# A change to a kernel

A Trainium2 kernel in raw Bass. Each change is traced through the code before it is run; then its result is given, and at the end why.

## The inputs

From the reference program:

~~~python
kernel_name = 'mk_decoder_preln_d1_seqx_r4_682b52'
~~~

The reference program's inputs, by name, type and shape:

~~~text
x: float32 [8, 512, 256]
ctx_1024: float32 [8, 64, 256]
mask_BxSxS2_if1: int32 [8, 512, 64]
L0_attn_w_qkv: float32 [768, 256]
L0_attn_w_out: float32 [256, 256]
L0_xattn_Wq: float32 [256, 256]
L0_xattn_bq: float32 [256]
L0_xattn_Wk: float32 [256, 256]
L0_xattn_bk: float32 [256]
L0_xattn_Wv: float32 [256, 256]
L0_xattn_bv: float32 [256]
L0_xattn_Wo: float32 [256, 256]
L0_xattn_bo: float32 [256]
L0_ffn_Wqkv: float32 [768, 256]
L0_ffn_bqkv: float32 [768]
L0_ffn_Wo: float32 [256, 256]
L0_ffn_bo: float32 [256]
L0_ffn_g1: float32 [256]
L0_ffn_be1: float32 [256]
L0_ffn_g2: float32 [256]
L0_ffn_be2: float32 [256]
L0_ffn_Wg: float32 [8, 256]
L0_ffn_W1: float32 [8, 256, 1024]
L0_ffn_b1: float32 [8, 1024]
L0_ffn_W2: float32 [8, 1024, 256]
L0_ffn_b2: float32 [8, 256]
~~~

## The kernel

This version passes the check below. Parts that the changes do not touch are left out, as marked.

~~~python
from contextlib import ExitStack
from itertools import islice
import concourse.bass as bass
from concourse import mybir
F32 = mybir.dt.float32
BF16 = mybir.dt.bfloat16
I32 = mybir.dt.int32
U32 = mybir.dt.uint32
ALU = mybir.AluOpType
ACT = mybir.ActivationFunctionType
AX = mybir.AxisListType
P = 128
B, S, D = 8, 512, 256
KD = D // P
TILES = S // P
# ... lines 16 to 33 left out
    def __init__(self, ctx, nc, name, per, ahead=0):
        self.sem = ctx.enter_context(nc.semaphore(name))
        self.per, self.ahead = per, ahead
    def count(self, n, k):
        return n * self.per + (k + self.ahead)
# ... lines 39 to 61 left out
CROSS_FILLS = ["s3", "oT0", "oT1", "out0", "out1", "xT2_0", "xT2_1", "q2_0", "q2_1", "shiftT2", "out2_0", "out2_1"]
FRONT_FILLS = ["xT0", "xT1", "q0", "k0", "q1", "k1"]
FILLS = ["s3", "oT0", "oT1", "out0", "out1", "v0", "v1", "xT2_0", "xT2_1", "q2_0", "q2_1", "vg", "shiftT", "ctxT",
# ... lines 65 to 67 left out
CROSS_MAX, WINDOW_MAX = 2 * TILES, 30
EARLY_MAX = 4
EARLY_BEFORE_S2 = min(EARLY_MAX, 1)
SCORE_MAX = CROSS_MAX + WINDOW_MAX
BEFORE_S3, BEFORE_HEADS, BEFORE_OUT0, BEFORE_OUT1, BEFORE_V0, BEFORE_V1, BEFORE_Q0, BEFORE_Q1, BEFORE_VG = 6, 8, 10, 12, 14, 16, 18, 20, 22
CROSS_EXP, WINDOW_EXP = PAIRS, 9 * GROUPS
CROSS_SUMS, WINDOW_SUMS = KD, GROUPS
# ... lines 75 to 78 left out
def attention_program(nc, t, mem, later_loads):
    ctx = ExitStack()
    with ctx:
        def sb(name, shape, dt=F32):
            return ctx.enter_context(nc.sbuf_tensor(name, shape, dt))
        def signal(name, per, ahead=0):
            return Signal(ctx, nc, name, per, ahead)
        def cross_signal(name, per, ahead=0):
            return Signal(ctx, nc, name, per, ahead - per)
        identf = sb("identf", [P, P])
        ident = sb("ident", [P, P], BF16)
# ... lines 90 to 94 left out
        w_qkv = sb("w_qkv", [P, KD, 3 * D])
# ... lines 96 to 118 left out
        xT = sb("xT", [P, KD, S])
# ... lines 120 to 125 left out
        top = sb("top", [P, TILES, HEADS])
        top_prefix = sb("top_prefix", [P, 2, HEADS])
        top2 = sb("top2", [P, TILES, HEADS])
        shift = sb("shift", [P, TILES, P], BF16)
        shiftT = sb("shiftT", [P, S], BF16)
        shift2, shiftT2 = shift, shiftT
        probs = sb("probs", [P, 2, GROUP_COLS])
        rden = sb("rden", [P, S])
        sums = sb("sums", [P, 2, S])
# ... lines 135 to 137 left out
        oT = sb("oT", [P, KD, S])
# ... lines 139 to 153 left out
        ps_max = mem["ps_a"]
        ps_exp = mem["ps_b"]
        ps_out = mem["ps_c"]
        ps_work = mem["ps_d"]
        first_loaded = signal("first_loaded", 0)
        consts_loaded = signal("consts_loaded", 0)
        consts_set = signal("consts_set", 0)
# ... lines 161 to 175 left out
        work_full = signal("work_full", len(FILLS), len(FRONT_FILLS) - len(CROSS_FILLS))
        xT_ready = signal("xT_ready", KD)
# ... lines 178 to 184 left out
        v_ready = signal("v_ready", 2)
        vprefix_ready = signal("vprefix_ready", 1)
        max_full = signal("max_full", SCORE_MAX, EARLY_MAX - CROSS_MAX)
        max_free = signal("max_free", SCORE_MAX, 2 + EARLY_MAX - CROSS_MAX)
        top_joined = signal("top_joined", 1)
        shift_hi = signal("shift_hi", 1)
        shift_ready = signal("shift_ready", 1)
        shiftT_ready = signal("shiftT_ready", 1)
# ... lines 193 to 196 left out
        exp_full = signal("exp_full", CROSS_EXP + WINDOW_EXP, -CROSS_EXP)
        exp_done = signal("exp_done", CROSS_EXP + WINDOW_EXP, 2 - CROSS_EXP)
        probs_cut = signal("probs_cut", 2 * HEADS)
        probs_used = signal("probs_used", CROSS_SUMS + WINDOW_SUMS, 2 - CROSS_SUMS)
# ... lines 201 to 266 left out
        def work_claim(pe, n, name):
            order, j = work_place(n, name)
            if j >= 2:
                pe.wait_ge(*released(n, order[j - 2]))
            elif order is FIRST_FILLS:
                pe.wait_ge(*released(-1, FRONT_FILLS[j - 2]))
            elif order is not FRONT_FILLS:
                pe.wait_ge(*released(n - 1, FILLS[j - 2]))
            return ps_work[:, j % 2, :]
        def work_take(eng, n, name):
            order, j = work_place(n, name)
            if order is FRONT_FILLS:
                filled = j + 1
            elif order is FIRST_FILLS:
                filled = len(FRONT_FILLS) + j + 1
            elif order is CROSS_FILLS:
                filled = work_full.count(n, j + 1 - len(FRONT_FILLS))
            else:
                filled = work_full.count(n, j + 1)
            eng.wait_ge(work_full.sem, filled)
            return ps_work[:, j % 2, :]
        with nc.Block() as block:
# ... lines 289 to 529 left out
                def shift_parts(n, tops, out, hi, ready):
                    nc.vector.tensor_scalar(out[:, :, 0:HEADS], tops[:, :, :], -1.0, None,
                                            ALU.mult).then_inc(hi.sem, 1)
                    dve.wait_ge(hi.sem, hi.count(n, 1))
                    nc.vector.scalar_tensor_tensor(out[:, :, HEADS:2 * HEADS], tops[:, :, :], -1.0,
                                                   out[:, :, 0:HEADS], ALU.mult, ALU.subtract
                                                   ).then_inc(ready.sem, 1)
# ... lines 537 to 671 left out
                def exps(n, user, fills):
                    for f, (lo, width) in fills:
                        act.wait_ge(exp_full.sem, exp_full.count(n, f + 1))
                        nc.scalar.activation(probs[:, user % 2, lo:lo + width], ps_exp[:, f % 2, 0:width],
                                             ACT.Exp).then_inc(exp_done.sem, 1)
# ... lines 677 to 686 left out
                def values(n, i):
                    copy_out(n, f"v{i}", v_ready, lambda ps: [
                        (v_ones[:, 2 * i:2 * i + 2, :, 0:HD], ps.rearrange("p (c h w) -> p c h w", c=2, w=HD))])
# ... lines 690 to 787 left out
            def _(pe):
# ... lines 789 to 803 left out
                def values(n, i):
                    ps = work_claim(pe, n, f"v{i}")
                    for c in (2 * i, 2 * i + 1):
                        for k in range(KD):
                            mm = nc.tensor.matmul(ps[:, (c % 2) * D:(c % 2 + 1) * D], xT[:, k, c * P:(c + 1) * P],
                                                  w_qkv[:, k, 2 * D:3 * D], start=(k == 0 and c % 2 == 0),
                                                  stop=(k == KD - 1), skip_group_check=True)
                    mm.then_inc(work_full.sem, 1)
# ... lines 812 to 842 left out
                def shift_transposes(n, name, src, ready):
                    ps = work_claim(pe, n, name)
                    pe.wait_ge(ready.sem, ready.count(n, 1))
                    for c in range(TILES):
                        mm = nc.tensor.transpose(ps.bitcast(BF16)[:, c * P:(c + 1) * P], src[:, c, :], ident[:, :])
                    mm.then_inc(work_full.sem, 1)
# ... lines 849 to 932 left out
                def source_keys(n):
                    ps = work_claim(pe, n, "k2")
                    pe.wait_ge(ctxT_ready.sem, ctxT_ready.count(n, 1))
                    for tile in range(KD):
                        for k in range(KD):
                            mm = nc.tensor.matmul(ps[:, tile * CTX:(tile + 1) * CTX], w_k2[:, k, tile * P:(tile + 1) * P],
                                                  ctxT[:, k, 0, :], start=(tile == 0 and k == 0), stop=(k == KD - 1),
                                                  skip_group_check=True)
# ... lines 941 to 961 left out
                def context_scores(n, tile, query_tiles):
# ... lines 963 to 965 left out
                    for c in query_tiles:
# ... lines 967 to 973 left out
                        for j in range(8):
                            mm = nc.tensor.matmul(ps[:, j * CTX:(j + 1) * CTX], q2_rows[0:SPLIT_ROWS, 8 * tile + j, c * P:(c + 1) * P],
                                                  k2_rows[0:SPLIT_ROWS, 8 * tile + j, :], start=False, stop=True,
                                                  skip_group_check=True)
# ... lines 978 to 1007 left out
                def iteration(n, window=True, cross=True, last=False):
                    def maxima(lo, hi):
                        if window:
                            for f in range(max(lo, EARLY_MAX), hi):
                                window_scores(n, f)
# ... lines 1013 to 1132 left out
E, DF = 8, 1024
KF = DF // P
MH, MD = 4, 64
M_SCALE = MD ** -0.5
POS = 16
# ... lines 1138 to 1152 stand in the diff
        "token0": ([P, TILES], F32, "c_token0"),
        "tile_rows": ([P, 64], F32, "c_tile_rows"),
# ... lines 1155 to 1161 stand in the diff
    for name, (shape, dt, src) in shapes.items():
# ... lines 1163 to 1169 stand in the diff
        else:
            loads.append((tensor[:, :], t[src]))
    return consts, loads
def mixing_program(nc, t, mem, consts, keep):
    ctx = ExitStack()
    with ctx:
        def sb(name, shape, dt=F32):
            return ctx.enter_context(nc.sbuf_tensor(name, shape, dt))
        def signal(name, per, ahead=0):
# ... lines 1179 to 1188 stand in the diff
        x_in = sb("m_x_in", [P, TILES, D])
        stats = sb("m_stats", [P, TILES, 6])
# ... lines 1191 to 1196 left out
        rstd1 = sb("m_rstd1", [P, TILES])
        xn = sb("m_xn", [P, TILES, D])
# ... lines 1199 to 1211 stand in the diff
        yT = oT
        best = sb("m_best", [P, TILES])
# ... lines 1214 to 1216 left out
        chosen = sb("m_chosen", [P, TILES, E], BF16)
# ... lines 1218 to 1221 left out
        next_row = sb("m_next_row", [P, 2, E])
# ... lines 1223 to 1232 left out
        row_b = sb("m_row_b", [P, TABLE])
        row_f = sb("m_row_f", [P, TABLE])
# ... lines 1235 to 1241 stand in the diff
        ln_stats = signal("m_ln_stats", TILES)
        ln_moments = signal("m_ln_moments", TILES)
# ... lines 1244 to 1252 left out
        y_ready = route_signal("m_y_ready", TILES)
# ... lines 1254 to 1271 stand in the diff
        is_best_ready = route_signal("m_is_best_ready", 1)
# ... lines 1273 to 1278 left out
        next_row_ready = route_signal("m_next_row_ready", 1, 1)
        place_ready = route_signal("m_place_ready", 1, 1)
# ... lines 1281 to 1289 left out
        sp_passed = signal("m_waits_passed_sync", 0)
# ... lines 1291 to 1299 stand in the diff
            if isinstance(n, int) and n == 0:
                j = MIX_WORK.index(name)
                return MIX_WORK, j, j % 2
            order = ROUTE_FILLS if isinstance(n, int) and n == NGROUPS else MIX_FILLS
            j = order.index(name)
            return order, j, (j + len(MIX_WORK)) % 2
        def work_claim(pe, n, name):
            order, j, bank = work_place(n, name)
            if j >= 2:
                pe.wait_ge(*released(n, order[j - 2]))
            elif order is not MIX_WORK:
                pe.wait_ge(*released(n - 1, MIX_FILLS[j - 2]))
            return ps_work[:, bank, :]
        def work_take(eng, n, name):
# ... lines 1314 to 1319 stand in the diff
                def load_x(m):
# ... lines 1321 to 1340 left out
                    load_rows(n)
# ... lines 1342 to 1348 stand in the diff
                with sp.Fori(1, NGROUPS - 1) as n:
# ... lines 1350 to 1357 left out
            @block.gpsimd
# ... lines 1359 to 1375 stand in the diff
                def bias(n):
                    pool.wait_ge(ln_done.sem, ln_done.count(n, TILES))
                    nc.gpsimd.tensor_tensor(xnb[:, :, :], xn[:, :, :], b_o[:, :].unsqueeze(1).broadcast_to([P, TILES, D]),
                                            ALU.add).then_inc(xnb_ready.sem, 1)
# ... lines 1380 to 1410 left out
            def _(dve):
                def ln_statistics(m):
                    dve.wait_ge(x_loaded.sem, x_loaded.count(m, 16 * B))
                    layernorm_statistics(nc, dve, x_in, stats, moments, passed, ln_stats, ln_moments, m)
                def ln_apply(m):
# ... lines 1416 to 1446 stand in the diff
                        ps = work_take(dve, n, f"out{i}")
                        nc.vector.tensor_tensor(mixed[:, 2 * i:2 * i + 2, :], ps.rearrange("p (c d) -> p c d", c=2),
                                                xnb[:, 2 * i:2 * i + 2, :], ALU.add).then_inc(mixed_ready.sem, 1)
                    dve.wait_ge(mixed_ready.sem, mixed_ready.count(n, 2))
# ... lines 1451 to 1462 left out
                def choose(n):
                    wide = [P, TILES, E]
# ... lines 1465 to 1467 left out
                    nc.vector.tensor_tensor(is_best[:, :, :], ps, best[:, :].unsqueeze(2).broadcast_to(wide),
                                            ALU.is_equal).then_inc(is_best_ready.sem, 1)
                    dve.wait_ge(is_best_ready.sem, is_best_ready.count(n, 1))
                    nc.vector.tensor_tensor(order[:, :, :], is_best[:, :, :], descending[:, :].unsqueeze(1).broadcast_to(wide),
                                            ALU.mult).then_inc(order_ready.sem, 1)
                    dve.wait_ge(order_ready.sem, order_ready.count(n, 1))
                    nc.vector.tensor_reduce(first[:, :], order[:, :, :], AX.X, ALU.max).then_inc(first_ready.sem, 1)
                    dve.wait_ge(first_ready.sem, first_ready.count(n, 1))
                    nc.vector.tensor_tensor(chosen[:, :, :], order[:, :, :], first[:, :].unsqueeze(2).broadcast_to(wide),
# ... lines 1477 to 1488 stand in the diff
                    dve.wait_ge(own_place_ready.sem, own_place_ready.count(n, 1))
                    nc.vector.tensor_reduce(slot_f[:, :], own_place[:, :, :], AX.X, ALU.add).then_inc(slot_f_ready.sem, 1)
                    dve.wait_ge(slot_f_ready.sem, slot_f_ready.count(n, 1))
                    nc.vector.tensor_copy(slot[:, :], slot_f[:, :]).then_inc(slot_ready.sem, 1)
                    dve.wait_ge(next_row_ready.sem, next_row_ready.count(n, 1))
# ... lines 1494 to 1519 stand in the diff
                        nonlocal done
                        done += 1
                        instruction.then_inc(tables.sem, 1)
                        dve.wait_ge(tables.sem, done)
                    dve.wait_ge(next_row_kept.sem, NGROUPS + 1)
                    nc.vector.tensor_copy(filler_row[:, :], next_row[:, 0, :]).then_inc(tables.sem, 1)
                    then(nc.vector.tensor_tensor(counts[:, :], next_row[:, 0, :], region0[:, :], ALU.subtract))
                    wide = [P, E, 64]
# ... lines 1528 to 1530 left out
                    wide = [P, E, E]
# ... lines 1532 to 1534 left out
                    wide = [P, TABLE, E]
# ... lines 1536 to 1540 left out
                    then(nc.vector.tensor_reduce(step0[:, :], passed_tiles[:, :, :], AX.X, ALU.add))
                    then(nc.vector.tensor_tensor(row_a[:, :], steps[:, :], step0[:, :], ALU.subtract))
                    then(nc.vector.tensor_scalar(row_b[:, :], row_a[:, :], float(P), None, ALU.mult))
                    then(nc.vector.scalar_tensor_tensor(row_f[:, :], expert_f[:, :], float(REGION), row_b[:, :],
# ... lines 1545 to 1553 stand in the diff
                iteration(0, route=False)
                with dve.Fori(1, NGROUPS - 1) as n:
                    iteration(n)
                iteration(NGROUPS - 1, last=True)
                iteration(NGROUPS, work=False)
# ... lines 1559 to 1565 stand in the diff
                            nc.scalar.activation(xT[:, k, :], ps, ACT.Copy).then_inc(xT_ready.sem, 1)
                        for tile in range(KD):
                            ps = work_take(act, n, f"q{tile}")
                            nc.scalar.activation(qT[:, tile, :], ps, ACT.Identity, scale=M_SCALE,
# ... lines 1570 to 1592 stand in the diff
                iteration(NGROUPS, work=False)
            @block.tensor
            def _(pe):
                def features(n):
                    for k in range(KD):
# ... lines 1598 to 1601 left out
                        mm.then_inc(work_full.sem, 1)
                def queries_or_keys(n, tiles):
                    pe.wait_ge(xT_ready.sem, xT_ready.count(n, KD))
                    for j in tiles:
                        ps = work_claim(pe, n, ("q0", "q1", "k0", "k1")[j])
                        for k in range(KD):
# ... lines 1608 to 1667 stand in the diff
                        pe.wait_ge(out_free.sem, out_free.count(n, 2 * i + 2 - TILES))
# ... lines 1669 to 1673 left out
                        mm.then_inc(work_full.sem, 1)
# ... lines 1675 to 1681 left out
                def logits(n):
# ... lines 1683 to 1689 left out
                def ranks(n):
                    ps = work_claim(pe, n, "ranks")
                    pe.wait_ge(chosen_ready.sem, chosen_ready.count(n, 1))
                    nc.tensor.matmul(ps[:, 0:TILES * E], before[:, :], chosen[:, :, :].rearrange("p c e -> p (c e)"),
                                     start=True, stop=False, skip_group_check=True)
                    for c in range(TILES - 1):
                        later = TILES - 1 - c
# ... lines 1697 to 1737 stand in the diff
                with pe.Fori(1, NGROUPS) as n:
                    iteration(n)
                iteration(NGROUPS, work=False)
UNROLL = 4
ROUNDS = STEPS // UNROLL
def expert_program(nc, t, mem, identf, keep):
    ctx = ExitStack()
    with ctx:
        def sb(name, shape, dt=F32):
            return ctx.enter_context(nc.sbuf_tensor(name, shape, dt))
        def signal(name, per, ahead=0):
            return Signal(ctx, nc, name, per, ahead)
# ... lines 1750 to 1754 left out
        row = sb("e_row", [P, UNROLL, ROW])
        token = sb("e_token", [P, UNROLL, 1], U32)
        yT = sb("e_yT", [P, 2, KD * P])
# ... lines 1758 to 1769 left out
        ps_out, ps_yT = mem["ps_c"], mem["ps_d"]
        w1, w2, b1 = keep["w1"], keep["w2"], keep["b1"]
        consts_loaded = signal("e_consts_loaded", 0)
        consts_set = signal("e_consts_set", 0)
        row_loaded = [signal(f"e_row_loaded{u}", 16) for u in range(UNROLL)]
        yT_full = signal("e_yT_full", 1)
        yT_ready = signal("e_yT_ready", 1)
# ... lines 1777 to 1779 left out
        out_full = signal("e_out_full", 1)
# ... lines 1781 to 1958 left out
        mem = {name: ctx.enter_context(nc.psum_tensor(name, [P, 2, 512], F32)) for name in ("ps_a", "ps_b", "ps_c", "ps_d")}
        consts, loads = mixing_constants(ctx, nc, t)
# ... lines 1961 to 1971 left out
    own = np.where(i[None, :] <= i[:, None], 0, NEG)
    previous = np.where(i[None, :] > i[:, None], 0, NEG)
    first = np.where(i[None, :] < PREFIX, 0, previous)
    col = np.arange(D)
    odd = (col % 32) // HD
# ... lines 1977 to 1979 left out
    sel_head = np.zeros((P, MH, P))
# ... lines 1981 to 2033 left out
~~~

## The check

Each version is built for the chip and then run in the instruction-level simulator with its race detector on. The run must end, and the outputs must be finite and agree with the reference within bounds. A version can fail by a data race, a semaphore race, a deadlock, NaN or inf, wrong values, a read of memory that it has not written, or a refusal by the build. The simulator fills memory that was never written with NaN and refuses most reads of bytes that still belong to an earlier tile.

## Change 1, to the kernel above

~~~diff
--- before.py
+++ after.py
@@ -1138,15 +1138,15 @@
 NGROUPS = S // (TILES * POS)
 STEPS = B * S // P + E
 TABLE = STEPS + 2
-ROUTE_FILLS = ["out0", "out1", "yT0", "yT1", "logits", "ranks", "totals"]
-MIX_FILLS = ["xT0", "xT1", "q0", "q1", "out0", "out1", "k0", "k1", "v0", "v1", "yT0", "yT1", "logits",
-             "shiftT", "ranks", "totals"]
+CONSTS_SET = 7
+ROUTE_FILLS = ["out0", "out1", "yT0", "yT1", "logits", "ranks"]
+MIX_FILLS = ["xT0", "xT1", "q0", "q1", "out0", "out1", "k0", "k1", "v0", "v1", "yT0", "yT1", "logits", "ranks"]
+SCORE_ORDER = ((0, 0), (1, 1), (0, 2), (1, 3), (1, 0), (0, 1), (1, 2), (0, 3))
 MIX_WORK = [f for f in MIX_FILLS if f not in ROUTE_FILLS]
 def mixing_constants(ctx, nc, t):
     shapes = {
         "identf": ([P, P], F32, "c_identity"), "ident": ([P, P], BF16, "c_identity16"),
         "mask_pos": ([P, P], BF16, "c_mask_pos"),
-        "sel_head": ([P, MH, P], BF16, "c_sel_head"),
         "before": ([P, P], BF16, "c_before"),
         "descending": ([P, E], F32, "c_descending"),
         "region0": ([P, E], F32, "c_region0"),
@@ -1155,7 +1155,7 @@
         "upto": ([P, E * E], F32, "c_upto"),
         "steps": ([P, TABLE], F32, "c_steps"),
         "w_qkv": ([P, KD, 3 * D], F32, "m_w_qkvT"), "w_o": ([P, KD, D], F32, "m_w_oT"), "w_g": ([P, KD, E], F32, "m_w_gT"),
-        "b_q": ([P, KD], F32, "m_b_q"), "b_k": ([P, KD], F32, "m_b_k"), "b_v": ([P, D], F32, "m_b_v"),
+        "b_q": ([P, KD], F32, "m_b_q"), "b_k": ([P, KD], F32, "m_b_k"), "b_v": ([P, KD], F32, "m_b_v"),
         "b_o": ([P, D], F32, "m_b_o"), "g1": ([P, D], F32, "m_g1"), "be1": ([P, D], F32, "m_be1"),
     }
     consts, loads = {}, []
@@ -1163,7 +1163,9 @@
         tensor = consts[name] = ctx.enter_context(nc.sbuf_tensor("m_" + name, shape, dt))
         if name.startswith("w_"):
             loads.append((tensor[:, :, :], t[src].rearrange("(k p) n -> p k n", p=P)))
-        elif name in ("b_v", "b_o", "g1", "be1"):
+        elif name == "b_v":
+            loads.extend((tensor[:, k:k + 1], t[src][k * P:(k + 1) * P].unsqueeze(1)) for k in range(KD))
+        elif name in ("b_o", "g1", "be1"):
             loads.append((tensor[:, :], t[src].partition_broadcast(P)))
         elif len(shape) == 3:
             loads.append((tensor[:, :, :], t[src]))
@@ -1179,10 +1181,9 @@
             return Signal(ctx, nc, name, per, ahead)
         def route_signal(name, per, ahead=0):
             return Signal(ctx, nc, name, per, ahead - per)
-        (identf, ident, mask_pos, sel_head, before, descending, region0, token0, tile_rows, upto, steps,
+        (identf, ident, mask_pos, before, descending, region0, token0, tile_rows, upto, steps,
          w_qkv, w_o, w_g, b_q, b_k, b_v, b_o, g1, be1) = consts.values()
         ones16 = sb("ones16", [P, P], BF16)
-        ones64 = sb("ones64", [P, MD])
         b_qs = sb("m_b_qs", [P, KD])
         half = sb("m_half", [P, TILES])
         eps = sb("m_eps", [P, TILES])
@@ -1199,13 +1200,13 @@
         xnb = sb("m_xnb", [P, TILES, D])
         xT = sb("m_xT", [P, KD, S])
         qT = sb("m_qT", [P, KD, S])
-        kT = sb("m_kT", [P, MH, S])
+        kT = sb("m_kT", [P, KD, S])
         v = sb("m_v", [P, TILES, D])
-        top = sb("m_top", [P, TILES, MH])
-        shift = sb("m_shift", [P, TILES, P], BF16)
-        shiftT = sb("m_shiftT", [P, S], BF16)
-        probs = sb("m_probs", [P, 2, MH * P])
-        rden = sb("m_rden", [P, 2, D])
+        least = sb("m_least", [P, TILES, MH])
+        probs = sb("m_probs", [P, TILES, MH * P])
+        total = sb("m_total", [P, TILES, MH])
+        scale = sb("m_scale", [P, TILES, MH])
+        probsT = sb("m_probsT", [P, 2, MH * P])
         oT = sb("m_oT", [P, KD, S])
         mixed = sb("m_mixed", [P, TILES, D])
         rows = sb("m_rows", [P, TILES, ROW])
@@ -1235,7 +1236,7 @@
         tile_need = probs[:, 0, :].rearrange("p (e k) -> p e k", e=E)
         gone = probs[:, 1, 0:TABLE * E].rearrange("p (j e) -> p j e", e=E)
         passed_tiles = qT[:, 0, 0:TABLE * E].rearrange("p (j e) -> p j e", e=E)
-        ps_max, ps_exp, ps_out, ps_work = mem["ps_a"], mem["ps_b"], mem["ps_c"], mem["ps_d"]
+        ps_pair, ps_turned, ps_work = (mem["ps_a"], mem["ps_b"]), mem["ps_c"], mem["ps_d"]
         consts_set = signal("m_consts_set", 0)
         x_loaded = signal("m_x_loaded", 16 * B)
         rows_loaded = signal("m_rows_loaded", 16 * B)
@@ -1254,18 +1255,17 @@
         work_full = signal("m_work_full", len(MIX_FILLS), -len(ROUTE_FILLS))
         xT_ready = signal("m_xT_ready", KD)
         q_ready = signal("m_q_ready", KD)
-        k_ready = signal("m_k_ready", MH)
+        k_ready = signal("m_k_ready", KD)
         v_ready = signal("m_v_ready", 2)
-        max_full = signal("m_max_full", TILES)
-        max_free = signal("m_max_free", TILES, 2)
-        shift_hi = signal("m_shift_hi", 1)
-        shift_ready = signal("m_shift_ready", 1)
-        shiftT_ready = signal("m_shiftT_ready", 1)
-        exp_full = signal("m_exp_full", TILES)
-        exp_done = signal("m_exp_done", TILES, 2)
-        probs_used = signal("m_probs_used", TILES, 2)
-        recip_done = signal("m_recip_done", TILES)
-        out_free = signal("m_out_free", TILES, 2)
+        scores_full = signal("m_scores_full", TILES)
+        least_ready = signal("m_least_ready", TILES)
+        exp_done = signal("m_exp_done", TILES)
+        scale_ready = signal("m_scale_ready", TILES)
+        probs_ready = signal("m_probs_ready", TILES)
+        turned = signal("m_turned", TILES, TILES)
+        probsT_ready = signal("m_probsT_ready", TILES, 2)
+        out_full = signal("m_out_full", TILES, 2)
+        out_free = signal("m_out_free", TILES, TILES)
         mixed_ready = route_signal("m_mixed_ready", 2)
         yT_ready = route_signal("m_yT_ready", KD)
         best_ready = route_signal("m_best_ready", 1)
@@ -1291,9 +1291,9 @@
         def released(n, name):
             kind, k = name.rstrip("01"), int(name[-1]) if name[-1] in "01" else 0
             sig, count = {
-                "xT": (xT_ready, k + 1), "q": (q_ready, k + 1), "k": (k_ready, 2 * k + 2), "v": (v_ready, k + 1),
-                "shiftT": (shiftT_ready, 1), "out": (mixed_ready, k + 1), "yT": (yT_ready, k + 1),
-                "logits": (is_best_ready, 1), "ranks": (place_ready, 1), "totals": (next_row_ready, 1),
+                "xT": (xT_ready, k + 1), "q": (q_ready, k + 1), "k": (k_ready, k + 1), "v": (v_ready, k + 1),
+                "out": (mixed_ready, k + 1), "yT": (yT_ready, k + 1),
+                "logits": (is_best_ready, 1), "ranks": (next_row_ready, 1),
             }[kind]
             return sig.sem, sig.count(n, count)
         def work_place(n, name):
@@ -1314,6 +1314,10 @@
             order, j, bank = work_place(n, name)
             eng.wait_ge(work_full.sem, j + 1 if order is MIX_WORK else work_full.count(n, j + 1))
             return ps_work[:, bank, :]
+        def scores_of(c):
+            return ps_pair[c // 2][:, c % 2, :]
+        def output_of(c):
+            return ps_pair[c // 2][:, c % 2, 0:D]
         with nc.Block() as block:
             @block.sync
             def _(sp):
@@ -1342,7 +1346,7 @@
                 load_x(0)
                 sp.dma_start(keep["b1"][:, :], t["e_b1"]).then_inc(weights_loaded.sem, 16)
                 iteration(0, False)
-                sp.wait_ge(consts_set.sem, 9)
+                sp.wait_ge(consts_set.sem, CONSTS_SET)
                 for i in range(1, SPARE_TILES):
                     sp.dma_start(t["sorted"][E * REGION + i * P:E * REGION + (i + 1) * P, :],
                                  filler[:, :]).then_inc(filler_sent.sem, 16)
@@ -1359,17 +1363,14 @@
             def _(pool):
                 nc.gpsimd.memset(half[:, :], -0.5).then_inc(consts_set.sem, 1)
                 nc.gpsimd.memset(eps[:, :], EPS).then_inc(consts_set.sem, 1)
-                nc.gpsimd.memset(shift[:, :, :], 0.0).then_inc(consts_set.sem, 1)
                 nc.gpsimd.memset(ones16[:, :], 1.0).then_inc(consts_set.sem, 1)
-                nc.gpsimd.memset(ones64[:, :], 1.0).then_inc(consts_set.sem, 1)
-                nc.gpsimd.memset(kT[:, :, :], 0.0).then_inc(consts_set.sem, 1)
                 nc.gpsimd.memset(rows[:, :, 2 * D:ROW], 0.0).then_inc(consts_set.sem, 1)
                 nc.gpsimd.memset(filler[:, :], 0.0).then_inc(consts_set.sem, 1)
-                pool.wait_ge(consts_set.sem, 8)
+                pool.wait_ge(consts_set.sem, CONSTS_SET - 2)
                 nc.gpsimd.memset(filler[:, 2 * D:2 * D + 1], NO_TOKEN).then_inc(consts_set.sem, 1)
                 nc.gpsimd.tensor_scalar(b_qs[:, :], b_q[:, :], M_SCALE, None, ALU.mult).then_inc(consts_set.sem, 1)
                 nc.gpsimd.tensor_copy(token[:, :], token0[:, :]).then_inc(token_next.sem, 1)
-                pool.wait_ge(consts_set.sem, 10)
+                pool.wait_ge(consts_set.sem, CONSTS_SET)
                 pool.dma_start(t["sorted"][E * REGION:E * REGION + P, :], filler[:, :]).then_inc(rows_sent.sem, 16)
                 def ln_first(m):
                     layernorm_rstd(nc, pool, moments, veps, eps[:, :], half[:, :], rstd, ln_moments, ln_veps, ln_rstd, m)
@@ -1416,31 +1417,22 @@
                     if not (isinstance(m, int) and m == 0):
                         dve.wait_ge(xnb_ready.sem, xnb_ready.count(m, 0))
                     layernorm_apply(nc, dve, x_in, xn, moments, rstd, ln_rstd, ln_done, m)
-                def values(n):
-                    for i in range(2):
-                        ps = work_take(dve, n, f"v{i}")
-                        nc.vector.tensor_tensor(v[:, 2 * i:2 * i + 2, :], ps.rearrange("p (c d) -> p c d", c=2),
-                                                b_v[:, :].unsqueeze(1).broadcast_to([P, 2, D]),
-                                                ALU.add).then_inc(v_ready.sem, 1)
-                def maxima(n):
-                    for c in range(TILES):
-                        dve.wait_ge(max_full.sem, max_full.count(n, c + 1))
-                        nc.vector.tensor_reduce(top[:, c, :], ps_max[:, c % 2, :].rearrange("p (h k) -> p h k", h=MH),
-                                                AX.X, ALU.max).then_inc(max_free.sem, 1)
-                def shift_parts(n):
-                    dve.wait_ge(max_free.sem, max_free.count(n, TILES))
-                    nc.vector.tensor_scalar(shift[:, :, 0:MH], top[:, :, :], -1.0, None, ALU.mult).then_inc(shift_hi.sem, 1)
-                    dve.wait_ge(shift_hi.sem, shift_hi.count(n, 1))
-                    nc.vector.scalar_tensor_tensor(shift[:, :, MH:2 * MH], top[:, :, :], -1.0, shift[:, :, 0:MH],
-                                                   ALU.mult, ALU.subtract).then_inc(shift_ready.sem, 1)
+                def maxima(n, c):
+                    dve.wait_ge(scores_full.sem, scores_full.count(n, 2 * (c // 2) + 2))
+                    nc.vector.tensor_reduce(least[:, c, :], scores_of(c).rearrange("p (h k) -> p h k", h=MH), AX.X, ALU.max,
+                                            negate=True).then_inc(least_ready.sem, 1)
                 def normalise(n, c):
-                    dve.wait_ge(probs_used.sem, probs_used.count(n, c + 1))
-                    nc.vector.reciprocal(rden[:, c % 2, :], ps_out[:, c % 2, D:2 * D]).then_inc(recip_done.sem, 1)
-                    dve.wait_ge(recip_done.sem, recip_done.count(n, c + 1))
-                    nc.vector.tensor_tensor(oT[:, :, c * P:(c + 1) * P],
-                                            ps_out[:, c % 2, 0:D].rearrange("p (t q) -> p t q", t=KD),
-                                            rden[:, c % 2, :].rearrange("p (t q) -> p t q", t=KD),
-                                            ALU.mult).then_inc(out_free.sem, 1)
+                    dve.wait_ge(exp_done.sem, exp_done.count(n, c + 1))
+                    nc.vector.reciprocal(scale[:, c, :], total[:, c, :]).then_inc(scale_ready.sem, 1)
+                    dve.wait_ge(scale_ready.sem, scale_ready.count(n, c + 1))
+                    own = probs[:, c, :].rearrange("p (h k) -> p h k", h=MH)
+                    nc.vector.tensor_tensor(own, own, scale[:, c, :].unsqueeze(2).broadcast_to([P, MH, P]),
+                                            ALU.mult).then_inc(probs_ready.sem, 1)
+                def take_output(n, c):
+                    dve.wait_ge(out_full.sem, out_full.count(n, c + 1))
+                    nc.vector.tensor_tensor(oT[:, :, c * P:(c + 1) * P], output_of(c).rearrange("p (t q) -> p t q", t=KD),
+                                            b_v[:, :].unsqueeze(2).broadcast_to([P, KD, P]),
+                                            ALU.add).then_inc(out_free.sem, 1)
                 def post_norm_statistics(n):
                     dve.wait_ge(xnb_ready.sem, xnb_ready.count(n, 0))
                     for i in range(2):
@@ -1477,12 +1469,12 @@
                                             ALU.is_equal).then_inc(chosen_ready.sem, 1)
                 def slots(n):
                     wide = [P, TILES, E]
-                    ps = work_take(dve, n, "ranks")[:, 0:TILES * E].rearrange("p (c e) -> p c e", c=TILES)
+                    bank = work_take(dve, n, "ranks")
+                    ps, totals = bank[:, 0:TILES * E].rearrange("p (c e) -> p c e", c=TILES), bank[:, TILES * E:(TILES + 1) * E]
                     dve.wait_ge(next_row_kept.sem, next_row_kept.count(n, 0))
                     nc.vector.tensor_tensor(place[:, :, :], ps, next_row[:, 0, :].unsqueeze(1).broadcast_to(wide),
                                             ALU.add).then_inc(place_ready.sem, 1)
-                    ps = work_take(dve, n, "totals")[:, 0:E]
-                    nc.vector.tensor_tensor(next_row[:, 1, :], ps, next_row[:, 0, :], ALU.add).then_inc(next_row_ready.sem, 1)
+                    nc.vector.tensor_tensor(next_row[:, 1, :], totals, next_row[:, 0, :], ALU.add).then_inc(next_row_ready.sem, 1)
                     dve.wait_ge(place_ready.sem, place_ready.count(n, 1))
                     nc.vector.tensor_tensor(own_place[:, :, :], place[:, :, :], chosen[:, :, :],
                                             ALU.mult).then_inc(own_place_ready.sem, 1)
@@ -1494,26 +1486,31 @@
                     nc.vector.tensor_copy(next_row[:, 0, :], next_row[:, 1, :]).then_inc(next_row_kept.sem, 1)
                 def iteration(n, work=True, route=True, last=False):
                     if route:
+                        take_output(n - 1, TILES - 1)
                         post_norm_statistics(n)
                         post_norm_apply(n)
                     if work:
-                        values(n)
-                    if work:
-                        maxima(n)
-                        shift_parts(n)
+                        maxima(n, 0)
+                        maxima(n, 1)
+                        if not last:
+                            ln_statistics(n + 1)
+                        normalise(n, 0)
+                        normalise(n, 1)
+                        maxima(n, 2)
+                        maxima(n, 3)
                     if route:
                         choose(n)
                     if work:
+                        normalise(n, 2)
+                        take_output(n, 0)
+                        normalise(n, 3)
+                        take_output(n, 1)
                         if not last:
-                            ln_statistics(n + 1)
-                        normalise(n, 0)
+                            ln_apply(n + 1)
                     if route:
                         slots(n)
                     if work:
-                        if not last:
-                            ln_apply(n + 1)
-                        for c in range(1, TILES):
-                            normalise(n, c)
+                        take_output(n, 2)
                 def step_tables():
                     done = 1
                     def then(instruction):
@@ -1545,9 +1542,8 @@
                                                         ALU.mult, ALU.add))
                     then(nc.vector.tensor_copy(keep["row_table"][:, :], row_f[:, :]))
                     then(nc.vector.tensor_scalar(keep["expert_table"][:, :], expert_f[:, :], float(E - 1), None, ALU.min))
-                dve.wait_ge(consts_set.sem, 10)
-                dve.sem_inc(max_free.sem, 2)
-                dve.sem_inc(out_free.sem, 2)
+                dve.wait_ge(consts_set.sem, CONSTS_SET)
+                dve.sem_inc(out_free.sem, TILES)
                 nc.vector.tensor_copy(next_row[:, 0, :], region0[:, :]).then_inc(next_row_kept.sem, 1)
                 ln_statistics(0)
                 ln_apply(0)
@@ -1559,7 +1555,21 @@
                 step_tables()
             @block.scalar
             def _(act):
+                def exps(n, c):
+                    act.wait_ge(least_ready.sem, least_ready.count(n, c + 1))
+                    act.wait_ge(turned.sem, turned.count(n, c + 1 - TILES))
+                    for h in range(MH):
+                        done = nc.scalar.activation(probs[:, c, h * P:(h + 1) * P], scores_of(c)[:, h * P:(h + 1) * P],
+                                                    ACT.Exp, bias=least[:, c, h:h + 1],
+                                                    accum_out=total[:, c, h:h + 1])
+                    done.then_inc(exp_done.sem, 1)
+                def turn(n, c):
+                    act.wait_ge(turned.sem, turned.count(n, c + 1))
+                    act.wait_ge(out_full.sem, out_full.count(n, c - 1))
+                    nc.scalar.activation(probsT[:, c % 2, :], ps_turned[:, c % 2, :], ACT.Copy).then_inc(probsT_ready.sem, 1)
                 def iteration(n, work=True, route=True):
+                    if route:
+                        turn(n - 1, TILES - 1)
                     if work:
                         for k in range(KD):
                             ps = work_take(act, n, f"xT{k}")
@@ -1570,23 +1580,26 @@
                                                  bias=b_qs[:, tile:tile + 1]).then_inc(q_ready.sem, 1)
                         for tile in range(KD):
                             ps = work_take(act, n, f"k{tile}")
-                            for odd in range(2):
-                                own = slice(MD * odd, MD * odd + MD)
-                                nc.scalar.activation(kT[own, 2 * tile + odd, :], ps[own, :], ACT.Identity,
-                                                     bias=b_k[own, tile:tile + 1]).then_inc(k_ready.sem, 1)
+                            nc.scalar.activation(kT[:, tile, :], ps, ACT.Identity,
+                                                 bias=b_k[:, tile:tile + 1]).then_inc(k_ready.sem, 1)
+                        for i in range(2):
+                            ps = work_take(act, n, f"v{i}")
+                            nc.scalar.activation(v[:, 2 * i:2 * i + 2, :], ps.rearrange("p (c d) -> p c d", c=2),
+                                                 ACT.Copy).then_inc(v_ready.sem, 1)
+                        exps(n, 0)
+                        exps(n, 1)
                     if route:
                         for k in range(KD):
                             ps = work_take(act, n, f"yT{k}")
                             nc.scalar.activation(yT[:, k, :], ps, ACT.Copy).then_inc(yT_ready.sem, 1)
                     if work:
-                        ps = work_take(act, n, "shiftT")
-                        nc.scalar.activation(shiftT[:, :], ps.bitcast(BF16)[:, 0:S], ACT.Copy).then_inc(shiftT_ready.sem, 1)
-                        for c in range(TILES):
-                            act.wait_ge(probs_used.sem, probs_used.count(n, c - 1))
-                            act.wait_ge(exp_full.sem, exp_full.count(n, c + 1))
-                            nc.scalar.activation(probs[:, c % 2, :], ps_exp[:, c % 2, :], ACT.Exp).then_inc(exp_done.sem, 1)
-                act.wait_ge(consts_set.sem, 10)
-                act.sem_inc(exp_done.sem, 2)
+                        turn(n, 0)
+                        turn(n, 1)
+                        exps(n, 2)
+                        exps(n, 3)
+                        turn(n, 2)
+                act.wait_ge(consts_set.sem, CONSTS_SET)
+                act.sem_inc(probsT_ready.sem, 2)
                 iteration(0, route=False)
                 with act.Fori(1, NGROUPS) as n:
                     iteration(n)
@@ -1608,60 +1621,49 @@
                             mm = nc.tensor.matmul(ps, w_qkv[:, k, j * P:(j + 1) * P], xT[:, k, :],
                                                   start=(k == 0), stop=(k == KD - 1))
                         mm.then_inc(work_full.sem, 1)
-                def all_values(n):
-                    for i in range(2):
-                        ps = work_claim(pe, n, f"v{i}")
-                        for c in (2 * i, 2 * i + 1):
-                            for k in range(KD):
-                                mm = nc.tensor.matmul(ps[:, (c % 2) * D:(c % 2 + 1) * D], xT[:, k, c * P:(c + 1) * P],
-                                                      w_qkv[:, k, 2 * D:3 * D], start=(k == 0 and c % 2 == 0),
-                                                      stop=(k == KD - 1), skip_group_check=True)
-                        mm.then_inc(work_full.sem, 1)
+                def projected_values(n, i):
+                    ps = work_claim(pe, n, f"v{i}")
+                    for c in (2 * i, 2 * i + 1):
+                        for k in range(KD):
+                            mm = nc.tensor.matmul(ps[:, (c % 2) * D:(c % 2 + 1) * D], xT[:, k, c * P:(c + 1) * P],
+                                                  w_qkv[:, k, 2 * D:3 * D], start=(k == 0 and c % 2 == 0),
+                                                  stop=(k == KD - 1), skip_group_check=True)
+                    mm.then_inc(work_full.sem, 1)
                 wide = mask_pos[:, :].unsqueeze(1).broadcast_to([P, MH, P])
-                def add(out, lhsT, rhs):
-                    return nc.tensor.matmul(out, lhsT, rhs, start=False, stop=True, skip_group_check=True)
-                def scores(n):
-                    pe.wait_ge(q_ready.sem, q_ready.count(n, KD))
-                    pe.wait_ge(k_ready.sem, k_ready.count(n, MH))
-                    for c in range(TILES):
-                        pe.wait_ge(max_free.sem, max_free.count(n, c - 1))
-                        ps = ps_max[:, c % 2, :]
-                        nc.tensor.matmul(ps.rearrange("p (h k) -> p h k", h=MH), ident[:, :], wide, start=True, stop=False,
-                                         skip_group_check=True)
-                        for h in range(MH):
-                            mm = add(ps[:, h * P:(h + 1) * P], qT[:, h // 2, c * P:(c + 1) * P], kT[:, h, c * P:(c + 1) * P])
-                        mm.then_inc(max_full.sem, 1)
-                def shift_transposes(n):
-                    ps = work_claim(pe, n, "shiftT")
-                    pe.wait_ge(shift_ready.sem, shift_ready.count(n, 1))
-                    for c in range(TILES):
-                        mm = nc.tensor.transpose(ps.bitcast(BF16)[:, c * P:(c + 1) * P], shift[:, c, :], ident[:, :])
-                    mm.then_inc(work_full.sem, 1)
-                def shifted(n, c):
-                    pe.wait_ge(exp_done.sem, exp_done.count(n, c - 1))
-                    ps = ps_exp[:, c % 2, :]
-                    nc.tensor.matmul(ps.rearrange("p (h k) -> p h k", h=MH), ident[:, :], wide, start=True, stop=False,
-                                     skip_group_check=True)
+                def scores(n, pair):
+                    if pair == 0:
+                        pe.wait_ge(q_ready.sem, q_ready.count(n, KD))
+                        pe.wait_ge(k_ready.sem, k_ready.count(n, KD))
+                    pe.wait_ge(out_free.sem, out_free.count(n, 2 * pair + 2 - TILES))
+                    for c in (2 * pair, 2 * pair + 1):
+                        nc.tensor.matmul(scores_of(c).rearrange("p (h k) -> p h k", h=MH), ident[:, :], wide,
+                                         start=True, stop=False, skip_group_check=True)
+                    for i, h in SCORE_ORDER:
+                        c = 2 * pair + i
+                        own = slice(MD * (h % 2), MD * (h % 2) + MD)
+                        mm = nc.tensor.matmul(scores_of(c)[:, h * P:(h + 1) * P],
+                                              qT[own, h // 2, c * P:(c + 1) * P], kT[own, h // 2, c * P:(c + 1) * P],
+                                              start=False, stop=True, skip_group_check=True)
+                        if (i, h) in SCORE_ORDER[-2:]:
+                            mm.then_inc(scores_full.sem, 1)
+                def probs_transposes(n, c):
+                    pe.wait_ge(probs_ready.sem, probs_ready.count(n, c + 1))
+                    pe.wait_ge(probsT_ready.sem, probsT_ready.count(n, c - 1))
                     for h in range(MH):
-                        add(ps[:, h * P:(h + 1) * P], kT[:, h, c * P:(c + 1) * P], qT[:, h // 2, c * P:(c + 1) * P])
-                    if c == 0:
-                        pe.wait_ge(shiftT_ready.sem, shiftT_ready.count(n, 1))
-                    for h in range(MH):
-                        mm = add(ps[:, h * P:(h + 1) * P], sel_head[:, h, :], shiftT[:, c * P:(c + 1) * P])
-                    mm.then_inc(exp_full.sem, 1)
+                        mm = nc.tensor.transpose(ps_turned[:, c % 2, h * P:(h + 1) * P], probs[:, c, h * P:(h + 1) * P], identf[:, :])
+                    mm.then_inc(turned.sem, 1)
                 def values(n, c):
                     if c == 0:
                         pe.wait_ge(v_ready.sem, v_ready.count(n, 2))
-                    pe.wait_ge(out_free.sem, out_free.count(n, c - 1))
-                    pe.wait_ge(exp_done.sem, exp_done.count(n, c + 1))
-                    for side in range(2):
-                        for h in range(MH):
-                            lo, col = MD * (h % 2), D * side + P * (h // 2)
-                            mm = nc.tensor.matmul(ps_out[lo:lo + MD, c % 2, col:col + P],
-                                                  v[:, c, MD * h:MD * h + MD] if side == 0 else ones64[:, :],
-                                                  probs[:, c % 2, h * P:(h + 1) * P],
-                                                  start=(side == 0 and h < 2), stop=True, skip_group_check=True)
-                    mm.then_inc(probs_used.sem, 1)
+                    if c % 2 == 0:
+                        pe.wait_ge(exp_done.sem, exp_done.count(n, c + 2))
+                    pe.wait_ge(probsT_ready.sem, probsT_ready.count(n, c + 1))
+                    for h in range(MH):
+                        lo, col = MD * (h % 2), P * (h // 2)
+                        mm = nc.tensor.matmul(output_of(c)[lo:lo + MD, col:col + P], v[:, c, MD * h:MD * h + MD],
+                                              probsT[:, c % 2, h * P:(h + 1) * P],
+                                              start=(h < 2), stop=True, skip_group_check=True)
+                    mm.then_inc(out_full.sem, 1)
                 def output(n):
                     for i in range(2):
                         ps = work_claim(pe, n, f"out{i}")
@@ -1697,41 +1699,44 @@
                         mm = nc.tensor.matmul(ps[:, (c + 1) * E:TILES * E].rearrange("p (c e) -> p c e", e=E), ones16[:, :],
                                               chosen[:, c, :].unsqueeze(1).broadcast_to([P, later, E]), start=False,
                                               stop=True, skip_group_check=True)
-                    mm.then_inc(work_full.sem, 1)
-                    ps = work_claim(pe, n, "totals")
                     for c in range(TILES):
-                        mm = nc.tensor.matmul(ps[:, 0:E], ones16[:, :], chosen[:, c, :], start=(c == 0), stop=(c == TILES - 1))
+                        mm = nc.tensor.matmul(ps[:, TILES * E:(TILES + 1) * E], ones16[:, :], chosen[:, c, :], start=False,
+                                              stop=True, skip_group_check=True)
                     mm.then_inc(work_full.sem, 1)
                 def iteration(n, work=True, route=True):
                     if work:
                         features(n)
+                    if route:
+                        values(n - 1, TILES - 1)
+                    if work:
                         queries_or_keys(n, (0, 1))
                     if route:
                         output(n)
                     if work:
                         queries_or_keys(n, (2, 3))
-                        all_values(n)
+                        projected_values(n, 0)
+                        scores(n, 0)
+                        projected_values(n, 1)
+                        scores(n, 1)
                     if route:
                         y_features(n)
                     if work:
-                        scores(n)
+                        probs_transposes(n, 0)
+                        probs_transposes(n, 1)
                     if route:
                         logits(n)
                     if work:
-                        shift_transposes(n)
-                        shifted(n, 0)
-                        shifted(n, 1)
                         values(n, 0)
+                        values(n, 1)
+                        probs_transposes(n, 2)
                     if route:
                         ranks(n)
                     if work:
-                        shifted(n, 2)
-                        values(n, 1)
-                        shifted(n, 3)
+                        probs_transposes(n, 3)
                         values(n, 2)
-                        values(n, 3)
-                pe.wait_ge(consts_set.sem, 10)
-                pe.sem_inc(probs_used.sem, 2)
+                pe.wait_ge(consts_set.sem, CONSTS_SET)
+                pe.sem_inc(turned.sem, TILES)
+                pe.sem_inc(out_full.sem, 2)
                 pe.sem_inc(next_row_ready.sem, 1)
                 pe.sem_inc(place_ready.sem, 1)
                 iteration(0, route=False)
~~~

### Trace

1. Hunks in order.
 - Fill lists: MIX_FILLS 16→14, ROUTE_FILLS 7→6, MIX_WORK 9→8; CONSTS_SET = 7; SCORE_ORDER is new.
 - Constants: `sel_head` goes; `b_v` becomes [P, KD] loaded by column.
 - Buffers: `kT` [P,KD,S], `probs` four slots, `least`, `total`, `scale`, `probsT`; `shift`, `shiftT`, `rden`, `top`, `ones64` go.
 - PSUM: ps_a/ps_b hold scores and then outputs, ps_c holds transposes, ps_d stays the work pair.
 - Signals replaced; `released` remapped; Pool memsets trimmed.
 - DVE, ACT and PE bodies and their order rewritten; `totals` joins the `ranks` bank.

2. Constants. Pool increments are half, eps, ones16, rows, filler = 5, matching `CONSTS_SET - 2`. NO_TOKEN and b_qs make 7, and every remaining printed wait is 7. The tuple unpack has 19 names against 19 keys in the same order. The `kT` memset is gone; ACT now writes `kT[:, tile, :]` on all 128 partitions for both tiles before `k_ready` reaches KD, so nothing unwritten is read.

3. Work fills. `work_full.count(n,k)` = 14n + k − 6. Iteration 0 makes 8 fills; n=1 starts at 8+j+1; at NGROUPS the previous total is 8 + 14(NGROUPS−1) = 14·NGROUPS − 6. The PE order xT, q, out, k, v0, v1, yT, logits, ranks equals MIX_FILLS. Bank parity is even throughout, since 8 and 14 are even.

4. Does n=1 overwrite iteration 0's v0 and v1? xT0 claims through "logits" of n=0, count 0, and xT1 through `next_row_ready` 1, which PE pre-increments. Neither covers v0/v1, but PE has already passed `pe.wait_ge(v_ready.sem, v_ready.count(n, 2))` in values(0,0). Both banks have been read.

5. Ranks with totals. The first matmul has start=True, clearing the bank's bits. Totals use columns TILES*E to (TILES+1)*E with start=False: c=0 overwrites and c=1..3 add, as the Trainium skill's PSUM page states for cleared bits. Release is `next_row_ready.count(n,1)` = n+1, against one pre-increment plus one per routed group. The place read comes earlier on DVE, which that skill calls strict FIFO.

6. Scores and their banks. scores(0,0) waits out_free 2 and scores(0,1) waits 4; the pre-increment is 4. At middle n, pair 0 waits 4n+2, which is take_output(n−1,0) and (n−1,1); pair 1 waits 4n+4, all four. In SCORE_ORDER the last two entries are (1,2) and (0,3), each the last of its tile, and maxima waits for both increments of the pair. E0 waits least, so M0's read of bank a0 is over; M1 on a1 uses another bank.

7. Row tiles: heads 0,2 use rows 0–63 and 1,3 use rows 64–127. Neighbours mostly alternate banks, but (1,3) then (1,0) go to one bank from different row tiles. The Trainium skill's PSUM page warns that different row tiles must not write one bank at the same time. Here both are on one PE queue, and the TensorE page says matmuls start and complete in program order, but that does not forbid overlap. Whether the simulator models this is not shown. It stays the main open risk; the columns are disjoint, so in-order execution gives right values.

8. Softmax chain. exps(n,c) waits turned.count(n,c−3) = 4n+c+1, i.e. transposes(n−1,c), so `probs`, and through probs_ready also `total` and `scale`, are free. normalise waits exp_done c+1. transposes wait probs_ready c+1 and probsT_ready 4n+c+1, where the pre-increment of 2 makes that turn(n,c−2). turn waits out_full.count(n,c−1) = 4n+c+1, i.e. values(n,c−2). For n=0, c=0: 1 ≤ 2. The two-slot rings close. `accum_out` is written by four activations and the last signals; ACT is strict FIFO.

9. Outputs over scores. values(n,0) waits exp_done 4n+2, so both reads of a0 and a1 are done; values(n,2) waits 4n+4; c=1 and c=3 follow on PE. h=0 starts rows 0–63 and h=1 rows 64–127; h=2,3 find clear bits at columns 128–255 and overwrite. All 256 columns are written before take_output.

10. Aliases. `yT = oT`. PE reads oT in output(n); ACT's yT copies wait for later PE fills; logits reads yT; values(n,0) follows logits on PE, and take_output(n,0) waits for it. take_output(n−1,3) precedes output(n) by out_free 4n+4. The step tables use probs and qT after the final take_output. Other aliases are left out.

11. `v` overwrite: values(n−1,3) is issued after features(n), before v0(n)'s fill. ACT writes v only after that fill's increment, and PE completes in order. qT, kT and xT are covered the same way by fills issued after their old readers.

12. Deadlock trace for middle n. PE: features, V3 of n−1, q, out, k, v0, S0, v1, S1, yT, T0, T1, logits, V0, V1, T2, ranks, T3, V2. ACT: turn3 of n−1 first, needing T3(n−1), already issued. DVE: N0/N1 need E0/E1, which precede yT on ACT; T0/T1 follow; choose needs logits, after T1. E2 follows turn1, so N2 can run and T2 follows. take_output 0 needs V0, before T2; N3 then frees T3; turn2 needs T2 and V0; V2 follows. slots needs ranks, which needs choose and T2. No cycle among these three.

13. `ln_apply(n+1)` now precedes slots(n) on DVE and waits `xnb_ready` and Pool's rstd. If Pool waited for slot(n) first, this would hang. Pool's loop order is left out and not guessed at. At NGROUPS V3, turn3 and take_output 3 of the last group remain, besides its routing, and each engine has its call.

14. Arithmetic. Scores put queries on partitions, `negate=True` gives −max as bias, and rows are normalised before the transpose. So adding b_v after the product equals adding it to v. `oT[p,t,:]` is feature 128t+p, and b_v column k holds entries k*P onward. The fp32 transpose with `identf` into F32 PSUM is legal by type. SBUF: probs +4, probsT +4, kT −4, rden −2, shift −1, shiftT −1, sel_head −1, b_v −1 KiB: it shrinks.

15. Weighing: no certain fault was found. The riskiest new access is values writing over scores in ps_a/ps_b, closed by `pe.wait_ge(exp_done.sem, exp_done.count(n, c + 2))`. What remains is the row-tile neighbour of step 7 and the unseen Pool order. The forecast is a pass, with a bank conflict the next likeliest.

Verdict before the run: it passes the check (chance of passing: 71 in 100).

### Result

The version failed with a data race.

~~~text
PsumBankConflict: PSUM bank conflict (core 0): PE WRITE(ps_a) and the earlier PE WRITE(ps_a) both use PSUM bank 1, partitions 0-31, and nothing orders them: the earlier instruction is PE instruction #4122 and engine PE is only synchronized with PE instructions through #4112. PSUM collision: two Tensor Engine matmuls from different row tiles (stationary operands at SBUF partitions 64 and 0, tiling mode 64x128) write the same PSUM bank quadrant (partitions 0-127 and 0-127) without ordering. The PE array runs different row tiles of one tiling mode concurrently; on trn2 this is NRT error 1004 (PSUM_COLLISION) at 4 or more fp32 columns per matmul and silently wrong sums at 1-2 columns.
Prior Instruction I-5617 :  PE Matmult out=[dt.float32@ps_a_set+896:[[1024, 128], [1, 128]]] in=[dt.float32@m_kT_set+66176:[[1024, 64], [1, 128]], dt.float32@m_qT_set+66176:[[1024, 64], [1, 128]]] start_tensor_calc=False stop_tensor_calc=True tile_size=(64, 128) tile_position=(64, 0) 
Current Instruction I-5618 :  PE Matmult out=[dt.float32@ps_a_set+512:[[1024, 128], [1, 128]]] in=[dt.float32@m_kT_set+128:[[1024, 64], [1, 128]], dt.float32@m_qT_set+128:[[1024, 64], [1, 128]]] start_tensor_calc=False stop_tensor_calc=True tile_size=(64, 128) tile_position=(0, 0) 
~~~

## Trying a fix

Step 7 names this fault. I-5617 is `(1, 3)` of `SCORE_ORDER`, writing `ps_a` at 896 from partition 64; I-5618 is `(1, 0)`, writing at 512 from partition 0. Both use bank 1. `(0, 1)` after `(0, 2)` repeats it; one wait between the halves must order both.

~~~diff
--- before.py
+++ after.py
@@ -1258,4 +1258,5 @@
         k_ready = signal("m_k_ready", KD)
         v_ready = signal("m_v_ready", 2)
+        scores_half = signal("m_scores_half", TILES)
         scores_full = signal("m_scores_full", TILES)
         least_ready = signal("m_least_ready", TILES)
@@ -1640,4 +1641,6 @@
                                          start=True, stop=False, skip_group_check=True)
                     for i, h in SCORE_ORDER:
+                        if (i, h) == SCORE_ORDER[4]:
+                            pe.wait_ge(scores_half.sem, scores_half.count(n, 2 * pair + 2))
                         c = 2 * pair + i
                         own = slice(MD * (h % 2), MD * (h % 2) + MD)
@@ -1645,4 +1648,6 @@
                                               qT[own, h // 2, c * P:(c + 1) * P], kT[own, h // 2, c * P:(c + 1) * P],
                                               start=False, stop=True, skip_group_check=True)
+                        if (i, h) in SCORE_ORDER[2:4]:
+                            mm.then_inc(scores_half.sem, 1)
                         if (i, h) in SCORE_ORDER[-2:]:
                             mm.then_inc(scores_full.sem, 1)
~~~

In each half a bank is written by one row tile only, and the wait stands between the halves. Both row tiles signal: two increments per pair, four per group, matching `2 * pair + 2`. The increments precede the wait on one queue, so no deadlock arises. One semaphore is added where the change dropped more than it added. The remaining risk is a fault the first one hid, likely in the left-out Pool order. Chance of passing: 83 in 100.

The patched version passed the check.

The run confirms that a wait between the halves of `SCORE_ORDER` clears the race, and no second fault showed; the patched version was not run on a chip. The patch cures the fault: both row tiles signal before either bank changes hands. It gives up overlap between the two halves of each pair and spends one semaphore. Since it orders both crossings at once, the run does not prove that `(0, 2)` to `(0, 1)` alone would fail.

## Why change 1 failed

The deciding rule stands in the Trainium skill's PSUM page: TensorE writes from different row tiles of one tiling mode may not share a bank and quadrant at one time. Being on one queue or in disjoint columns does not lift it.

The kernel before change 1 used `kT[:, h, ...]`, zeroed by a memset and contracted over all 128 partitions, so its score matmuls had no 64-row tiles.

On a chip. The fault is not the simulator's alone: the PSUM page measured error 1004 at four or more columns, and here there are 128. This kernel on a chip: not run.

The trace in hindsight. Step 7 found the exact pair: "(1,3) then (1,0) go to one bank from different row tiles." It then fell back on "in-order execution gives right values" and on "Whether the simulator models this is not shown", after stating itself that program order "does not forbid overlap". Disjoint columns were taken as mitigation, but the rule goes by bank and quadrant. With no wait between the two entries, the printed tuple and `own` already decided that the version fails.

"Neighbours mostly alternate banks" also looked only at adjacent entries. `(0, 2)` and `(0, 1)` share bank 0 from different row tiles, with two matmuls and no wait between them, and no step examined that pair.

Step 15 said that no certain fault was found, named the `values` writes as the riskiest new access and forecast a pass although step 7 was still open. The counts in steps 2, 3, 6 and 8 and the space total in step 14, a fall of about 2 KiB, hold on recount.

To carry over. When a change splits a matmul's contraction into row tiles, list the start partition of the operands and the PSUM bank and output quadrants of each matmul. Two different row tiles of one tiling mode that write the same bank and quadrant need a wait or an explicit drain between them, or separate banks, whatever their columns or queue order.
